# A change to a kernel

A Trainium2 kernel in raw Bass. Each change is traced through the code before it is run; then its result is given, and at the end why.

## The inputs

From the reference program:

~~~python
kernel_name = 'mk_macaron_d1_jaxref_r8_5de910'
_drawn_inputs = setup_inputs
def setup_inputs(seed: int=0):
    np.random.seed(seed)
    _w = jnp.asarray
    def _L0_attn_setup():
        import jax, jax.numpy as jnp
        import numpy as np
        BATCH, SEQ, D_MODEL, STATE_DIM = (8, 256, 128, 128)
        def _cayley_circulant_eigenvalues(a_params, n):
            half_n = n // 2
            a_full = jnp.zeros((n,), dtype=a_params.dtype)
            a_full = a_full.at[1:half_n].set(a_params[:half_n - 1])
            a_full = a_full.at[half_n + 1:].set(-a_params[:half_n - 1][::-1])
            omega = jnp.fft.fft(a_full).imag
            w2 = omega * omega
            denom = 1.0 + w2
            return ((1.0 - w2) / denom + 1j * (-2.0 * omega / denom)).astype(jnp.complex64)
        key = jax.random.key(seed)
        k1, k2, k3, k4 = jax.random.split(key, 4)
        u = jax.random.normal(k1, (BATCH, SEQ, D_MODEL), dtype=jnp.float32)
        a_params = jax.random.normal(k2, (STATE_DIM // 2,), dtype=jnp.float32) * 0.1
        B_w = jax.random.normal(k3, (STATE_DIM, D_MODEL), dtype=jnp.float32) / np.sqrt(D_MODEL).astype(np.float32)
        C_w = jax.random.normal(k4, (D_MODEL, STATE_DIM), dtype=jnp.float32) / np.sqrt(STATE_DIM).astype(np.float32)
        D = jnp.zeros((D_MODEL,), dtype=jnp.float32)
        return {'u': u, 'a_params': a_params, 'B_w': B_w, 'C_w': C_w, 'D': D}
    _L0_attn_in = _L0_attn_setup()
    def _L0_ffn_setup():
        import jax, jax.numpy as jnp
        import numpy as np
        B, S, D = (4, 256, 128)
        E = 8
        F = 512
        T = B * S
        CAP = 160
        key = jax.random.key(seed)
        k1, k2, k3, k4 = jax.random.split(key, 4)
        inputs = jax.random.normal(k1, (B, S, D), dtype=jnp.float32)
        gate_w = jax.random.normal(k2, (D, E), dtype=jnp.float32) / np.sqrt(D)
        w1 = jax.random.normal(k3, (E, D, F), dtype=jnp.float32) / np.sqrt(D)
        w2 = jax.random.normal(k4, (E, F, D), dtype=jnp.float32) / np.sqrt(F)
        return {'inputs': inputs, 'gate_w': gate_w, 'w1': w1, 'w2': w2}
    _L0_ffn_in = _L0_ffn_setup()
    _d = {'L0_attn_u': _L0_attn_in['u'], 'L0_attn_a_params': _L0_attn_in['a_params'], 'L0_attn_B_w': _L0_attn_in['B_w'], 'L0_attn_C_w': _L0_attn_in['C_w'], 'L0_attn_D': _L0_attn_in['D'], 'L0_ffn_gate_w': _L0_ffn_in['gate_w'], 'L0_ffn_w1': _L0_ffn_in['w1'], 'L0_ffn_w2': _L0_ffn_in['w2']}
    _x0 = _d['L0_attn_u']
    _d['L0_attn_u'] = jax.random.normal(jax.random.fold_in(jax.random.key(seed), 1), (8, 512, 128), dtype=_x0.dtype)
    del _x0
    return _d
def setup_inputs(seed=0):
    import zlib
    import numpy as np
    out = dict(_drawn_inputs(seed))
    spreads = {'L0_attn_D': (0.0, 0.8)}
    factors = {}
    for name, (base, spread) in spreads.items():
        noise = np.random.default_rng([zlib.crc32(name.encode()), seed]).standard_normal(out[name].shape)
        drawn = base * np.exp(spread * noise) if base else spread * noise
        out[name] = jnp.asarray(drawn.astype(out[name].dtype))
    for name, factor in factors.items():
        out[name] = (out[name] * factor).astype(out[name].dtype)
    return out
~~~

## The kernel

This version passes the check below. Parts that the changes do not touch are left out, as marked.

~~~python
import concourse.bass as bass
from concourse import mybir
from contextlib import ExitStack
def macaron_moe_ssm_kernel(nc, x_in, x_turned, a_params, b_w, c_w, c_w_turned, d_skip, gate_w, w1, w2,
                           const_center, const_early, const_late, out):
    F32, F16, BF16, I16, I32, U32 = (mybir.dt.float32, mybir.dt.float16, mybir.dt.bfloat16, mybir.dt.int16,
                                     mybir.dt.int32, mybir.dt.uint32)
    ALU, ACT, AX = mybir.AluOpType, mybir.ActivationFunctionType, mybir.AxisListType.X
    NB, SEQ, D = x_in.shape
    E, _, F = w1.shape
    P = 128
    T = NB * SEQ
    TB = SEQ // P
    NG = SEQ // TB
    PITCH = D + E
    NT = T // P
    CAP = 160
    SLOTS = E * CAP
    NS = SLOTS // P
    FC = F // P
    HC = FC // 2
# ... lines 22 to 31 stand in the diff
    ctx = ExitStack()
    with ctx:
        def sb(name, shape, dt=F32):
            return ctx.enter_context(nc.sbuf_tensor(name, shape, dt))
        def sem(name):
            return ctx.enter_context(nc.semaphore(name))
        pair = [ctx.enter_context(nc.psum_tensor(f"pair{i}", [P, 1024], F32)) for i in range(4)]
        bank = [pair[i // 2][:, (i % 2) * 512:(i % 2 + 1) * 512] for i in range(8)]
# ... lines 40 to 42 left out
        at = [0]
        def part(n):
            at[0] += n
# ... lines 46 to 52 stand in the diff
        after_bf = sb("after_bf", [P, P], BF16)
        rev_bf = sb("rev_bf", [P, E], BF16)
        token_half = sb("token_half", [P, NT], F16)
        strip_no = sb("strip_no", [P, NSTRIP, NT], I16)
        place_no = sb("place_no", [P, SW, NT], I16)
        warm_in = sb("warm_in", [P, SEQ], BF16)
        ones_bf = sb("ones_bf", [P, P], BF16)
        restart = [[sb(f"restart{n}_{k}", [P, E, (b1 - b0) * TB], BF16) for k, (b0, b1) in enumerate(PIECES[n])]
# ... lines 61 to 63 left out
        bw = sb("bw", [P, D])
        cw = sb("cw", [P, P])
        cwT = sb("cwT", [P, D + E])
        dsk = sb("dsk", [P, 1])
        gate = sb("gate", [P, E])
        gate_c = sb("gate_c", [P, Q])
        w1s = sb("w1s", [P, E, F])
# ... lines 71 to 77 stand in the diff
        is_top = sb("is_top", [P, NT, E], BF16)
        key = sb("key", [P, NT, E], BF16)
        top_key = sb("top_key", [P, NT])
        chosen = [[sb(f"chosen{n}_{k}", [P, E, (b1 - b0) * TB], BF16) for k, (b0, b1) in enumerate(PIECES[n])]
                  for n in range(2)]
        counted = [[sb(f"counted{n}_{k}", [P, E, (b1 - b0) * TB], BF16) for k, (b0, b1) in enumerate(PIECES[n])]
                   for n in range(2)]
        own_count = sb("own_count", [P, E, NT])
        count = sb("count", [P, NT])
# ... lines 87 to 92 stand in the diff
        hot_tok = sb("hot_tok", [P, NSTRIP, NT], F16)
        unfilled = sb("unfilled", [SW, NSTRIP])
        below = sb("below", [SW, NSTRIP])
        tok_low = sb("tok_low", [SW, NSTRIP])
# ... lines 97 to 102 stand in the diff
        gsd = sb("gsd", [P, NS])
        table_load = sb("table_load", [P, 2])
        grs = sb("grs", [P, NS])
        lg = sb("lg", [P, NS, E])
        lgx = sb("lgx", [P, NS])
        pe_ = sb("prob_e", [P, NS, E])
        psm = sb("prob_sum", [P, NS])
        prc = sb("prob_rc", [P, NS])
        gscale = sb("gscale", [P, NS])
# ... lines 112 to 117 left out
        ct = sb("ct", [P, NG + 1])
        st = sb("st", [P, NG + 1])
# ... lines 120 to 129 left out
        lgs = sb("lgs", [P, NT, E])
# ... lines 131 to 133 left out
        ssd = sb("ssd", [P, 4, TB])
        srs = sb("srs", [P, 2, TB])
# ... lines 136 to 142 stand in the diff
        zc = sb("zc", [P, NG])
# ... lines 144 to 149 stand in the diff
            return rows[b * SEQ:(b + 1) * SEQ, :].rearrange("(p c) d -> p c d", c=TB)
        warm_set, eps_set, place_set, d_center = sem("warm_set"), sem("eps_set"), sem("place_set"), sem("d_center")
        d_early, d_late, d_gate, d_par, d_bw, d_cw, d_cwT, d_dsk = (
            sem(f"d_{n}") for n in ("early", "late", "gate", "par", "bw", "cw", "cwT", "dsk"))
        d_w1 = [sem(f"d_w1_{i}") for i in range(2)]
        d_w2 = [sem(f"d_w2_{i}") for i in range(2)]
        d_xt = [sem(f"d_xt{b}") for b in range(NB)]
        d_x1 = [sem(f"d_x1_{b}") for b in range(NB)]
# ... lines 158 to 163 stand in the diff
        cg_ps, cg_sb, bh_ps, x0_sb, gh_ps, gg_sb = (sem(n) for n in ("cg_ps", "cg_sb", "bh_ps", "x0_sb", "gh_ps",
                                                                      "gg_sb"))
        xj_r, vt_ps, vt_sb, k_ps, k_sb, k0_sb, gate_parts, out_table, turns = (
            sem(n) for n in ("xj_r", "vt_ps", "vt_sb", "k_ps", "k_sb", "k0_sb", "gate_parts", "out_table", "turns"))
        logits = sem("logits")
# ... lines 169 to 190 stand in the diff
        def y_of(b):
            return y_pair(b)[:, :, E:E + 2 * PITCH].rearrange("p h (r c) -> p h r c", c=PITCH)
        def experts_before(j):
            return -(-(j + 1) * P // CAP)
        def tiles_before(e):
            return -(-(e + 1) * CAP // P)
        def steps(text):
            return [(word[0], int(word[1])) for word in text.split()]
        pe_steps = steps("i0 x1 i1 x2 u0 i2 d0 i3 u1 i4 l0 l1 u2 i5 d1 i6 i7 l2 l3 l4 l5 u3 i8 i9 d2 l6 l7 l8 l9 "
# ... lines 200 to 205 left out
        def _(sp):
            sp.dma_start(center[:, :], const_center).then_inc(d_center, 16)
            for b in range(NB):
                sp.dma_start(xt[:, b * SEQ:(b + 1) * SEQ], x_turned[:, b * SEQ:(b + 1) * SEQ]).then_inc(d_xt[b], 16)
            sp.dma_start(bw[:, :], b_w).then_inc(d_bw, 16)
            sp.dma_start(cw[:, :], c_w).then_inc(d_cw, 16)
            sp.dma_start(cwT[:, 0:D], c_w_turned).then_inc(d_cwT, 16)
            sp.dma_start(cl[:, :], const_late).then_inc(d_late, 16)
            for i in range(2):
                h = slice(i * E // 2, (i + 1) * E // 2)
                sp.dma_start(w1s[:, h, :], w1[h].rearrange("e d f -> d e f")).then_inc(d_w1[i], 16)
# ... lines 217 to 229 stand in the diff
        def _(pool):
            links = [0]
            def link(ins):
                links[0] += 1
                ins.then_inc(pool_chain, 1)
                pool.wait_ge(pool_chain, links[0])
# ... lines 236 to 241 left out
            nc.gpsimd.tensor_copy(rev_bf[:, :], rev)
            nc.gpsimd.tensor_copy(before_bf[:, :], before_p)
            nc.gpsimd.tensor_copy(after_bf[:, :], after_p)
            nc.gpsimd.tensor_copy(ident_bf[:, :], ident).then_inc(pool_set, 1)
# ... lines 246 to 288 stand in the diff
            act.dma_start(gate[:, :], gate_w).then_inc(d_gate, 16)
            act.dma_start(ce[:, :], const_early).then_inc(d_early, 16)
# ... lines 291 to 295 left out
            nc.scalar.copy(place_no[:, :, :], iota_place.unsqueeze(2).broadcast_to([P, SW, NT])).then_inc(place_set, 1)
            for k, (b0, b1) in enumerate(TURNED):
                rows = (b1 - b0) * Q
                act.wait_ge(lgT_ps, k + 1)
                nc.scalar.copy(lgT[0:rows, k, :], bank[2 + k][0:rows, :]).then_inc(lgT_sb, 1)
            act.wait_ge(cg_ps, 1)
            nc.scalar.copy(cwT[:, D:D + E], bank[4][:, 0:E]).then_inc(cg_sb, 1)
            act.wait_ge(bh_ps, 1)
            nc.scalar.copy(xj[:, 0, :], bank[6][:, 0:D]).then_inc(x0_sb, 1)
            act.wait_ge(gh_ps, 1)
            nc.scalar.copy(gg[:, :, :], bank[4][:, 0:2 * PITCH].rearrange("p (k c) -> p k c", k=2)).then_inc(gg_sb, 1)
            def copy_w1(e):
                act.wait_ge(w1c_ps, e + 1)
                nc.scalar.copy(w1s[:, e, :], bank[e % 2][:, :]).then_inc(w1c_sb, 1)
# ... lines 310 to 312 left out
            nc.scalar.copy(vt[:, :, :], bank[5][:, :].rearrange("p (j f) -> p j f", j=TB)).then_inc(vt_sb, 1)
            act.wait_ge(k_ps, 1)
            nc.scalar.copy(tab[:, E + PITCH:E + 2 * PITCH], bank[4][:, PITCH:2 * PITCH])
            nc.scalar.copy(tab[:, E + 2 * PITCH:E + 4 * PITCH], bank[6][:, 0:2 * PITCH]).then_inc(k_sb, 1)
            for e in range(E // 2, E):
                copy_w1(e)
            def slots(n):
                def slot_in(j):
                    act.wait_ge(slotT_ps, n * NS + j + 1)
# ... lines 322 to 331 left out
                for kind, i in act_steps:
                    if kind == "i":
                        slot_in(i)
                    elif kind == "g":
                        act.wait_ge(rated, n * NS + NS)
                        nc.scalar.activation(gsd[:, :], gmv[:, :, 1], ACT.Sqrt, bias=eps[:, 0:1]).then_inc(gsd_r, 1)
                        nc.scalar.activation(table_load[:, 1:2], eps[:, 0:1], ACT.Exp)
                    elif kind == "e":
                        act.wait_ge(lg_r, n + 1)
                        nc.scalar.activation(pe_[:, :, :], lg[:, :, :], ACT.Exp).then_inc(pe_r, 1)
# ... lines 342 to 354 stand in the diff
                    act.wait_ge(lag_ps, b - 1)
                nc.scalar.copy(uT[:, b % 2, :], bank[4][:, :]).then_inc(uT_sb, 1)
            def deviation(b):
                act.wait_ge(svar, b + 1)
                if b >= 4:
                    act.wait_ge(y_read, b - 3)
                nc.scalar.activation(ssd[:, b % 4, :], smv[:, b % 2, :, 1], ACT.Sqrt, bias=eps[:, 0:1]).then_inc(ssd_r, 1)
            def normalise(b):
                act.wait_ge(snb_r, b + 1)
                if b >= 2:
                    act.wait_ge(uT_ps, b - 1)
# ... lines 366 to 370 left out
            deviation(1)
            normalise(0)
# ... lines 373 to 379 stand in the diff
                    deviation(i + 2)
                    normalise(i + 2)
            slots(1)
        @block.vector
        def _(dve):
            links = [0]
            def link(ins):
                links[0] += 1
                ins.then_inc(dve_chain, 1)
                dve.wait_ge(dve_chain, links[0])
# ... lines 390 to 446 left out
            def rate(logits_in, t0, wd):
                ts = slice(t0, t0 + wd)
                def by_batch(a):
                    return a.rearrange("p (b c) e -> p b c e", c=TB)
                link(V.reduce_max(top[:, ts].rearrange("p (b c) -> p b c", c=TB), logits_in, axis=AX))
                return V.tensor_tensor(by_batch(is_top[:, ts, :]), logits_in,
                                       by_batch(top[:, ts].unsqueeze(2).broadcast_to([P, wd, E])), ALU.is_equal)
            def choose(n, k, t0, wd):
                first = PIECES[n][k][0] * TB
                ts = slice(t0, t0 + wd)
                link(V.tensor_tensor(key[:, ts, :], is_top[:, ts, :],
                                     rev_bf[:, :].unsqueeze(1).broadcast_to([P, wd, E]), ALU.mult))
                link(V.reduce_max(top_key[:, ts], key[:, ts, :], axis=AX))
                return V.tensor_tensor(chosen[n][k][:, :, t0 - first:t0 - first + wd].rearrange("p e t -> p t e"),
# ... lines 461 to 467 stand in the diff
                        dve.wait_ge(logits, g + 1)
                        nb = g1_ - g0
                        turned = bank[2 + g][:, 0:TB * nb * Q].rearrange("p (c b q) -> p b c q", b=nb, q=Q)
                        ins = rate(turned[:, :, :, 0:E], g0 * TB, nb * TB)
                        if g == 0:
                            link(ins)
                            choose(n, k, g0 * TB, nb * TB)
                    dve.wait_ge(logits, len(TURNED) + 1)
                    link(rate(plain(bank[1], TB), (NB - 1) * TB, TB))
                    t0 = TURNED[-1][0] * TB
# ... lines 478 to 488 stand in the diff
                V.tensor_tensor_scan(counted[n][k][:, :, :].rearrange("p e t -> p (e t)"),
# ... lines 490 to 543 stand in the diff
                    link(V.reciprocal(grs[:, :], gsd[:, :]))
                    dve.wait_ge(slot_logits, n + 1)
                    link(V.tensor_tensor(lg[:, :, :], bank[2][:, 0:NS * E].rearrange("p (t e) -> p t e", e=E),
                                         grs[:, :].unsqueeze(2).broadcast_to([P, NS, E]), ALU.mult))
                    link(V.reduce_max(lgx[:, :], lg[:, :, :], axis=AX))
                    V.tensor_tensor(lg[:, :, :], lg[:, :, :], lgx[:, :].unsqueeze(2).broadcast_to([P, NS, E]),
                                    ALU.subtract).then_inc(lg_r, 1)
# ... lines 551 to 555 left out
                for kind, i in dve_steps:
# ... lines 557 to 560 left out
                    elif kind == "d":
                        dve.wait_ge(eo_ps, n * E + i + 1)
                        V.tensor_copy(eoT[:, i * CAP:(i + 1) * CAP], bank[6 + i % 2][:, 0:CAP]).then_inc(eo_sb, 1)
                    elif kind == "f":
                        half_prob_end()
                    elif kind == "p":
                        if n == 0:
                            powers(ct, st, i, i + 1)
                            if i + 1 == NG.bit_length() - 1:
                                V.memset(z[:, 0:1], 0.0).then_inc(turns, 1)
# ... lines 571 to 585 stand in the diff
            def stats(b):
                dve.wait_ge(d_x1[b], 16)
                for c in range(TB):
                    ins = V.bn_stats(sstat[:, b % 2, c, :], x1[:, b * TB + c, :])
# ... lines 590 to 595 left out
            def shift(b):
                dve.wait_ge(svar, b + 1)
                dve.wait_ge(ssd_r, b + 1)
                if b >= 2:
                    dve.wait_ge(u_r, b - 1)
# ... lines 601 to 629 stand in the diff
                dve.wait_ge(y_ps, b + 1)
                part_of = lgu[:, :, :].rearrange("p (h r) e -> p h r e", h=2)
                sd = ssd[:, b % 4, :].rearrange("p (h r) -> p h r", h=2)
                for r, at_ in enumerate((0, E + 2 * PITCH)):
                    ins = V.tensor_tensor(part_of[:, :, r, :], y_pair(b)[:, :, at_:at_ + E],
                                          sd[:, :, r:r + 1].broadcast_to([P, 2, E]), ALU.mult)
                link(ins)
                V.tensor_tensor(lgs[:, b * TB:(b + 1) * TB, :].rearrange("p (h r) e -> p h r e", h=2),
                                y_of(b)[:, :, :, D:PITCH], part_of, ALU.add).then_inc(y_read, 1)
# ... lines 639 to 642 left out
            for i in range(NB):
                turn_back(i)
                if i + 2 < NB:
# ... lines 646 to 648 left out
                if i >= 1:
                    add_back(i - 1)
# ... lines 651 to 671 stand in the diff
            M = nc.tensor.matmul
            def keep_warm(n, to=4):
                for _ in range(n):
                    M(bank[to][:, :], ones_bf[:, :], warm_in[:, :], start=True, stop=True)
            pe.wait_ge(warm_set, 1)
            keep_warm(6)
            pe.wait_ge(d_center, 16)
            pe.wait_ge(d_gate, 16)
            M(bank[5][:, 0:E], center[:, :], gate[:, :], start=True, stop=True).then_inc(gate_ps, 1)
            keep_warm(2)
            pe.wait_ge(gate_sb, 1)
            def omega():
                pe.wait_ge(d_early, 16)
                pe.wait_ge(d_par, 16)
                M(bank[5][:, E:E + 1], sines[0:P // 2, :], par[:, :], start=True, stop=True).then_inc(omega_ps, 1)
# ... lines 687 to 692 left out
            def turn_logits(k):
                rows = (TURNED[k][1] - TURNED[k][0]) * Q
# ... lines 695 to 700 left out
            def gate_last():
                pe.wait_ge(d_xt[NB - 1], 16)
# ... lines 703 to 706 left out
            def center_w1(e0, e1):
                for e in range(e0, e1):
# ... lines 709 to 712 left out
                    M(bank[e % 2][:, :], center[:, :], w1s[:, e, :], start=True, stop=True).then_inc(w1c_ps, 1)
            def rank(n, k):
                nb = PIECES[n][k][1] - PIECES[n][k][0]
                pe.wait_ge(marked, piece(n, k) + 1)
                if k >= 1:
                    pe.wait_ge(rank_read, piece(n, k - 1) + 1)
                flat = bank[RANKS[n]][:, 0:nb * TB * E]
                q = flat.rearrange("p (e b c) -> p e b c", e=E, c=TB)
                for before in range(k):
                    last = (PIECES[n][before][1] - PIECES[n][before][0]) * TB - 1
                    M(flat.rearrange("p (e t) -> p e t", e=E), ones_bf[:, :],
                      counted[n][before][:, :, last:last + 1].broadcast_to([P, E, nb * TB]),
# ... lines 725 to 757 stand in the diff
                            ins.then_inc(slot_logits, 1)
                    elif kind == "u":
                        pe.wait_ge(slotT_sb, n * NS + tiles_before(i))
                        for half in range(2):
                            if i >= 1:
                                pe.wait_ge(h_sb, n * 2 * E + 2 * (i - 1) + half + 1)
                            for c in range(HC):
                                ch = half * HC + c
                                ins = M(bank[4 + half][:, c * CAP:(c + 1) * CAP],
# ... lines 767 to 779 left out
                    else:
# ... lines 781 to 783 left out
                        if i >= 2:
                            pe.wait_ge(row_sb, n * NS + i - 1)
# ... lines 786 to 794 left out
            M(bank[4][:, 0:E], cw[:, :], gate_c[:, 0:E], start=True, stop=True).then_inc(cg_ps, 1)
            pe.wait_ge(d_late, 16)
            pe.wait_ge(d_bw, 16)
            M(bank[6][:, 0:D], basis_in[:, 0:P], bw[:, :], start=True, stop=True)
            M(bank[6][:, D:2 * D], basis_in[:, P:2 * P], bw[:, :], start=True, stop=True).then_inc(bh_ps, 1)
            pe.wait_ge(cg_sb, 1)
            pe.wait_ge(d_cwT, 16)
            M(bank[4][:, 0:PITCH], basis_out, cwT[:, :], start=True, stop=True)
            M(bank[4][:, PITCH:2 * PITCH], basis_turned, cwT[:, :], start=True, stop=True).then_inc(gh_ps, 1)
# ... lines 804 to 810 stand in the diff
            for k in range(TB):
                ins = nc.tensor.transpose(bank[5][:, k * P:(k + 1) * P], xj[:, k, :], ident)
            ins.then_inc(vt_ps, 1)
            for k in range(TB):
                at_ = k % 2 * PITCH
                ins = M(bank[4 + 2 * (k // 2)][:, at_:at_ + PITCH], xj[:, k, :], gg[:, 0, :], start=True, stop=True)
# ... lines 817 to 822 left out
            def turn_u(b):
                pe.wait_ge(u_r, b + 1)
                if b >= 1:
                    pe.wait_ge(uT_sb, b)
                for c in range(TB):
                    ins = nc.tensor.transpose(bank[4][:, c * P:(c + 1) * P], u[:, b % 2, c, :], ident)
                ins.then_inc(uT_ps, 1)
            def group_sums(b):
                pe.wait_ge(uT_sb, b + 1)
                if b >= 1:
                    pe.wait_ge(va_r, b)
# ... lines 834 to 836 left out
                ins.then_inc(v_ps, 1)
            def within_pairs(b):
                if b >= 2:
                    pe.wait_ge(x2_r, b - 1)
                    pe.wait_ge(y_read, b - 1)
# ... lines 842 to 849 left out
            def within_rest(b):
# ... lines 851 to 856 left out
                M(y[:, 1, E + PITCH:2 * E + 2 * PITCH], ut[3], tab0[:, :], start=False, stop=False,
                  skip_group_check=True).then_inc(lag_ps, 1)
            def read_out(b):
                pe.wait_ge(state_r, b + 1)
# ... lines 861 to 865 left out
                ins.then_inc(y_ps, 1)
            pe.wait_ge(row_sb, NS)
# ... lines 868 to 870 left out
            keep_warm(14, 6)
            turn_u(0)
            for i in range(NB):
                group_sums(i)
                if i >= 1:
                    read_out(i - 1)
                within_pairs(i)
# ... lines 878 to 894 stand in the diff
    eye = np.eye(P)
    k = np.arange(P) % (P // 2)
    rows = np.arange(1, P + 1)
    sines = -2.0 * np.sin(2 * np.pi * ((rows[:, None] * k[None, :]) % P) / P)
    sines[P // 2 - 1:, :] = 0.0
    TB = 4
    t = np.arange(NT)[None, :]
    low = ((t // TB) * P * TB + n[:, None] * TB + t % TB) % (NT * P // 2) + 1.0
    token_code = np.where(np.arange(NT)[None, :] < NT // 2, low, -low)
    early = np.concatenate([
# ... lines 905 to 911 stand in the diff
    alt = (-1.0) ** n
    re_in, im_in = cos, -sin
# ... lines 914 to 916 left out
    late = np.concatenate([re_in, im_in, im_in, -re_in, re_out, im_out, im_out, -re_out], axis=1)
# ... lines 918 to 922 left out
    ins = {n: np.ascontiguousarray(inputs[n]) for n in (
        "L0_attn_u", "L0_attn_a_params", "L0_attn_B_w", "L0_attn_C_w", "L0_attn_D", "L0_ffn_gate_w", "L0_ffn_w1", "L0_ffn_w2")}
# ... lines 925 to 939 left out
~~~

## The check

Each version is built for the chip and then run in the instruction-level simulator with its race detector on. The run must end, and the outputs must be finite and agree with the reference within bounds. A version can fail by a data race, a semaphore race, a deadlock, NaN or inf, wrong values, a read of memory that it has not written, or a refusal by the build. The simulator fills memory that was never written with NaN and refuses most reads of bytes that still belong to an earlier tile.

## Change 1, to the kernel above

~~~diff
--- before.py
+++ after.py
@@ -22,10 +22,11 @@
     Q = 32
     SW = 64
     NSTRIP = SLOTS // SW
-    PIECES = [[(0, NB)], [(0, 3), (3, 6), (6, NB)]]
+    PIECES = [[(0, NB)], [(0, 2), (2, 4), (4, 6), (6, 7), (7, NB)]]
+    RW = D + 2
+    ARRIVE = [(0, 2), (2, 4), (4, 7), (7, NS)]
     TURNED = [(0, 4), (4, NB - 1)]
     HALF = NT // 2
-    ROUTE_FROM = PIECES[1][0][1]
     RANKS = [2, 6]
     SKIP = 2.0 * T
     EPS = 1e-5
@@ -46,7 +47,7 @@
             return ce[:, at[0] - n:at[0]]
         ident, sines = part(P), part(P)
         before_p, after_p = part(P), part(P)
-        rev, iota_place, iota_strip, token_code = part(E), part(SW), part(NSTRIP), part(NT)
+        rev, iota_place, iota_strip, token_code, token_no = part(E), part(SW), part(NSTRIP), part(NT), part(NT)
         basis_in, basis_out, basis_turned = cl[:, 0:2 * P], cl[:, 2 * P:3 * P], cl[:, 3 * P:4 * P]
         ident_bf = sb("ident_bf", [P, P], BF16)
         before_bf = sb("before_bf", [P, P], BF16)
@@ -71,7 +72,7 @@
         w2s = sb("w2s", [P, E, FC, D])
         xt = sb("xt", [P, T])
         x1 = sb("x1", [P, NT, D])
-        x2 = sb("x2", [P, NT, D])
+        x2 = sb("x2", [P, NT, RW])
         xT = sb("xT", [P, 2, SEQ])
         lgT = sb("lgT", [P, 2, SEQ])
         top = sb("top", [P, NT])
@@ -87,6 +88,7 @@
         over = sb("over", [P, NT])
         slot_f = sb("slot_f", [P, NT])
         slot_i = sb("slot_i", [P, NT], I16)
+        slot_u = sb("slot_u", [P, NT], U32)
         split_i = sb("split_i", [P, 2, NT], I16)
         hot_place = sb("hot_place", [P, SW, NT], F16)
         hot_strip = sb("hot_strip", [P, NSTRIP, NT], F16)
@@ -97,6 +99,8 @@
         tok_high = sb("tok_high", [SW, NSTRIP])
         tok = sb("tok", [P, NS], U32)
         xg = sb("xg", [P, NS, D])
+        xs = sb("xs", [P, NS, RW])
+        tok_s = sb("tok_s", [P, NS], U32)
         xcT = sb("xcT", [P, SLOTS])
         gstat = sb("gstat", [P, NS, 6])
         gmv = sb("gmv", [P, NS, 2])
@@ -136,7 +140,6 @@
         snb = sb("snb", [P, 2, TB])
         u = sb("u", [P, 2, TB, D])
         uT = sb("uT", [P, 2, SEQ])
-        vq = sb("vq", [P, NG])
         va = sb("va", [P, NG])
         vb = sb("vb", [P, NG])
         z = sb("z", [P, NG + 1])
@@ -144,6 +147,7 @@
         zs = sb("zs", [P, NG])
         state = sb("state", [P, 2, NG])
         x1_dram = nc.dram_tensor("x1_scratch", [T, D], F32, kind="Internal").ap()
+        slots_dram = nc.dram_tensor("slots_scratch", [SLOTS, RW], F32, kind="Internal").ap()
         x_rows = x_in.rearrange("b s d -> (b s) d")
         out_rows = out.rearrange("b s d -> (b s) d")
         def tiles(rows, b):
@@ -158,6 +162,8 @@
         d_fill = sem("d_fill")
         d_gather = [sem(f"d_gather{j}") for j in range(NS)]
         d_scatter = sem("d_scatter")
+        d_empty, d_push = sem("d_empty"), sem("d_push")
+        d_slots = [sem(f"d_slots{g}") for g in range(len(ARRIVE))]
         d_out = sem("d_out")
         pool_set, pool_chain, dve_chain = sem("pool_set"), sem("pool_chain"), sem("dve_chain")
         gate_ps, gate_sb, omega_ps = sem("gate_ps"), sem("gate_sb"), sem("omega_ps")
@@ -169,22 +175,20 @@
         lgT_ps, lgT_sb = sem("lgT_ps"), sem("lgT_sb")
         def piece(n, k):
             return n * len(PIECES[0]) + k
-        def hot_parts(n, k):
-            t0, t1 = (b * TB for b in PIECES[n][k])
-            return [(t0, (t0 + t1) // 2), ((t0 + t1) // 2, t1)] if n == 0 else [(t0, t1)]
-        def parts_before(n, k):
-            return sum(len(hot_parts(m, j)) for m in range(2) for j in range(len(PIECES[m])) if (m, j) < (n, k))
+        HOT_PARTS = [(0, HALF), (HALF, NT)]
+        def arrival(j):
+            return next(g for g, (j0, j1) in enumerate(ARRIVE) if j0 <= j < j1)
         marked, ranked, rank_read, hot, placed, indexed = (sem(n) for n in ("marked", "ranked", "rank_read", "hot",
                                                                             "placed", "indexed"))
+        empty_set, token_set, slotted, tok_r = (sem(n) for n in ("empty_set", "token_set", "slotted", "tok_r"))
         w1c_ps, w1c_sb = sem("w1c_ps"), sem("w1c_sb")
         rated, slotT_ps, slotT_sb, slot_logits = (sem(n) for n in ("rated", "slotT_ps", "slotT_sb", "slot_logits"))
         gsd_r, lg_r, pe_r = (sem(n) for n in ("gsd_r", "lg_r", "pe_r"))
         h_ps, h_sb, eo_ps, eo_sb, row_ps, row_sb = (sem(n) for n in ("h_ps", "h_sb", "eo_ps", "eo_sb", "row_ps",
                                                                      "row_sb"))
         svar, ssd_r, snb_r, u_r = (sem(n) for n in ("svar", "ssd_r", "snb_r", "u_r"))
-        uT_ps, uT_sb, v_ps, vq_sb, va_r, vb_r, z_r = (sem(n) for n in ("uT_ps", "uT_sb", "v_ps", "vq_sb", "va_r",
-                                                                       "vb_r", "z_r"))
-        zc_r, zs_r, state_r, lag_ps, y_ps, y_read, x2_r = (sem(n) for n in ("zc_r", "zs_r", "state_r", "lag_ps",
+        uT_ps, uT_sb, v_ps, va_r, z_r = (sem(n) for n in ("uT_ps", "uT_sb", "v_ps", "va_r", "z_r"))
+        zs_r, state_r, lag_ps, y_ps, y_read, x2_r = (sem(n) for n in ("zs_r", "state_r", "lag_ps",
                                                                             "y_ps", "y_read", "x2_r"))
         def y_pair(b):
             return pair[b % 2][:, :].rearrange("p (h c) -> p h c", h=2)
@@ -217,13 +221,19 @@
                 for e in range(i * E // 2, (i + 1) * E // 2):
                     sp.dma_start(w2s[:, e, :, :], w2[e].rearrange("(c p) d -> p c d", p=P)).then_inc(d_w2[i], 16)
             sp.dma_start(x1_dram, x_rows).then_inc(d_fill, 16)
+            sp.wait_ge(empty_set, 1)
+            sp.dma_start(slots_dram.rearrange("(j p) c -> p j c", p=P), xs[:, :, :]).then_inc(d_empty, 16)
             sp.wait_ge(d_fill, 16)
             sp.wait_ge(d_scatter, 16 * NS)
             for b in range(NB):
                 sp.dma_start(x1[:, b * TB:(b + 1) * TB, :], tiles(x1_dram, b)).then_inc(d_x1[b], 16)
             for b in range(NB):
                 sp.wait_ge(x2_r, b + 1)
-                sp.dma_start(tiles(out_rows, b), x2[:, b * TB:(b + 1) * TB, :]).then_inc(d_out, 16)
+                sp.dma_start(tiles(out_rows, b), x2[:, b * TB:(b + 1) * TB, 0:D]).then_inc(d_out, 16)
+            sp.wait_ge(d_push, 16 * NT)
+            for g, (j0, j1) in enumerate(ARRIVE):
+                sp.dma_start(xs[:, j0:j1, :], slots_dram[j0 * P:j1 * P, :].rearrange("(j p) c -> p j c", p=P))\
+                    .then_inc(d_slots[g], 16)
             sp.wait_ge(d_out, 16 * NB)
             sp.wait_ge(d_scatter, 16 * NS * 2)
         @block.gpsimd
@@ -246,43 +256,46 @@
             nc.gpsimd.tensor_copy(strip_no[:, :, :], iota_strip.unsqueeze(2).broadcast_to([P, NSTRIP, NT]))
             nc.gpsimd.tensor_copy(token_half[:, :], token_code).then_inc(pool_set, 1)
             nc.gpsimd.memset(xg[:, :, :], 0.0).then_inc(pool_set, 1)
+            link(nc.gpsimd.memset(xs[:, :, :], 0.0))
+            nc.gpsimd.memset(xs[:, :, D:D + 1], SKIP).then_inc(empty_set, 1)
+            nc.gpsimd.memset(x2[:, :, D + 1:RW], 0.0)
+            nc.gpsimd.tensor_copy(x2[:, :, D:D + 1], token_no.unsqueeze(2)).then_inc(token_set, 1)
             pool.wait_ge(gate_sb, 1)
             nc.gpsimd.tensor_copy(eye_gate[:, 0:D], ident)
             nc.gpsimd.tensor_copy(eye_gate[:, D:PITCH], gate_c[:, 0:E])
             nc.gpsimd.tensor_copy(tab[:, 0:E], gate_c[:, 0:E])
             nc.gpsimd.tensor_copy(tab0[:, PITCH:PITCH + E], gate_c[:, 0:E]).then_inc(gate_parts, 1)
-            def gather(n):
-                pool.wait_ge(indexed, n + 1)
+            def gather():
+                pool.wait_ge(indexed, 1)
                 pool.wait_ge(pool_set, 3)
-                if n == 1:
-                    pool.wait_ge(d_out, 16 * NB)
-                    pool.wait_ge(row_sb, NS)
                 for j in range(NS):
-                    pool.indirect_dma_start(xg[:, j, :], None, (x_rows, out_rows)[n],
+                    pool.indirect_dma_start(xg[:, j, :], None, x_rows,
                                             bass.IndirectOffsetOnAxis(ap=tok[:, j:j + 1], axis=0),
                                             bounds_check=T - 1, oob_is_err=False).then_inc(d_gather[j], 16)
             def scatter(n):
-                if n == 0:
-                    pool.wait_ge(d_fill, 16)
+                pool.wait_ge(*((d_fill, 16), (d_out, 16 * NB))[n])
+                if n == 1:
+                    pool.wait_ge(tok_r, 1)
                 for j in range(NS):
                     pool.wait_ge(row_sb, n * NS + j + 1)
                     pool.indirect_dma_start((x1_dram, out_rows)[n],
-                                            bass.IndirectOffsetOnAxis(ap=tok[:, j:j + 1], axis=0),
+                                            bass.IndirectOffsetOnAxis(ap=(tok, tok_s)[n][:, j:j + 1], axis=0),
                                             xnew[:, j, :], None,
                                             bounds_check=T - 1, oob_is_err=False).then_inc(d_scatter, 16)
-            gather(0)
+            def push(k):
+                b0, b1 = PIECES[1][k]
+                pool.wait_ge(slotted, k + 1)
+                pool.wait_ge(x2_r, b1)
+                for t in range(b0 * TB, b1 * TB):
+                    pool.indirect_dma_start(slots_dram, bass.IndirectOffsetOnAxis(ap=slot_u[:, t:t + 1], axis=0),
+                                            x2[:, t, :], None,
+                                            bounds_check=SLOTS - 1, oob_is_err=False).then_inc(d_push, 16)
+            gather()
             scatter(0)
-            pool.wait_ge(turns, 1)
-            for b in range(NB):
-                pool.wait_ge(vq_sb, b + 1)
-                if b >= 1:
-                    pool.wait_ge(z_r, b)
-                nc.gpsimd.tensor_tensor(vb[:, :], vq[:, :], st[:, 0:NG], ALU.mult).then_inc(vb_r, 1)
-                pool.wait_ge(z_r, b + 1)
-                if b >= 1:
-                    pool.wait_ge(state_r, b)
-                nc.gpsimd.tensor_tensor(zc[:, :], z[:, 0:NG], ct[:, 0:NG], ALU.mult).then_inc(zc_r, 1)
-            gather(1)
+            pool.wait_ge(token_set, 1)
+            pool.wait_ge(d_empty, 16)
+            for k in range(len(PIECES[1])):
+                push(k)
             scatter(1)
         @block.scalar
         def _(act):
@@ -342,13 +355,6 @@
                     else:
                         relu(i)
             slots(0)
-            def turned_part(b):
-                act.wait_ge(v_ps, b + 1)
-                if b >= 1:
-                    act.wait_ge(vb_r, b)
-                v = bank[5][:, 0:NG]
-                nc.scalar.copy(vq[0:P // 2, :], v[P // 2:P, :])
-                nc.scalar.copy(vq[P // 2:P, :], v[0:P // 2, :]).then_inc(vq_sb, 1)
             def copy_uT(b):
                 act.wait_ge(uT_ps, b + 1)
                 if b >= 2:
@@ -373,7 +379,6 @@
             copy_uT(0)
             normalise(1)
             for i in range(NB):
-                turned_part(i)
                 if i + 1 < NB:
                     copy_uT(i + 1)
                 if i + 2 < NB:
@@ -461,7 +466,7 @@
                                        key[:, ts, :], top_key[:, ts].unsqueeze(2).broadcast_to([P, wd, E]), ALU.is_equal)
             def plain(a, wd):
                 return a[:, 0:wd * E].rearrange("p (b c e) -> p b c e", c=TB, e=E)
-            def mark(n, k, parts=(True, True)):
+            def mark(n, k):
                 b0, b1 = PIECES[n][k]
                 if n == 0:
                     for g, (g0, g1_) in enumerate(TURNED):
@@ -478,11 +483,8 @@
                     link(choose(n, k, t0, NT - t0))
                 else:
                     wd = (b1 - b0) * TB
-                    if parts[0]:
-                        dve.wait_ge(y_read, b1)
-                        link(rate(lgs[:, b0 * TB:b1 * TB, :].rearrange("p (b c) e -> p b c e", c=TB), b0 * TB, wd))
-                    if not parts[1]:
-                        return
+                    dve.wait_ge(y_read, b1)
+                    link(rate(lgs[:, b0 * TB:b1 * TB, :].rearrange("p (b c) e -> p b c e", c=TB), b0 * TB, wd))
                     link(choose(n, k, b0 * TB, wd))
                 count_up(n, k)
             def count_up(n, k):
@@ -490,54 +492,51 @@
                                      restart[n][k][:, :, :].rearrange("p e t -> p (e t)"),
                                      chosen[n][k][:, :, :].rearrange("p e t -> p (e t)"), 0.0,
                                      ALU.mult, ALU.add).then_inc(marked, 1)
-            def make_hot(n, k, parts=(True, True)):
+            def number(n, k, into):
                 b0, b1 = PIECES[n][k]
                 wd = (b1 - b0) * TB
                 ts = slice(b0 * TB, b1 * TB)
-                if parts[0]:
-                    dve.wait_ge(ranked, piece(n, k) + 1)
-                    if n == 0:
-                        dve.wait_ge(pool_set, 2)
-                        dve.wait_ge(place_set, 1)
-                    rank = bank[RANKS[n]][:, 0:wd * E].rearrange("p (e t) -> p e t", e=E)
-                    V.tensor_tensor(own_count[:, :, ts], rank, chosen[n][k][:, :, :], ALU.mult).then_inc(rank_read, 1)
-                    dve.wait_ge(rank_read, piece(n, k) + 1)
-                    link(V.reduce_sum(count[:, ts], own_count[:, :, ts].rearrange("p e t -> p t e"), axis=AX))
-                    V.tensor_scalar(over[:, ts], count[:, ts], CAP + 0.5, SKIP, ALU.is_gt, ALU.mult)
-                    link(V.scalar_tensor_tensor(slot_f[:, ts], top_key[:, ts], -float(CAP), count[:, ts],
-                                                ALU.mult, ALU.add))
-                    link(V.scalar_tensor_tensor(slot_i[:, ts], slot_f[:, ts], float(SLOTS - 1), over[:, ts],
-                                                ALU.add, ALU.add))
-                    V.tensor_scalar(split_i[:, 0, ts], slot_i[:, ts], SW - 1, None, ALU.bitwise_and)
-                    link(V.tensor_scalar(split_i[:, 1, ts], slot_i[:, ts], SW.bit_length() - 1, None,
-                                         ALU.logical_shift_right))
-                if not parts[1]:
-                    return
-                link(V.tensor_tensor(hot_strip[:, :, ts], split_i[:, 1, ts].unsqueeze(1).broadcast_to([P, NSTRIP, wd]),
-                                     strip_no[:, :, ts], ALU.is_equal))
-                V.tensor_tensor(hot_tok[:, :, ts], hot_strip[:, :, ts],
-                                token_half[:, ts].unsqueeze(1).broadcast_to([P, NSTRIP, wd]), ALU.mult)
-                for t0, t1 in hot_parts(n, k):
+                dve.wait_ge(ranked, piece(n, k) + 1)
+                rank = bank[RANKS[n]][:, 0:wd * E].rearrange("p (e t) -> p e t", e=E)
+                V.tensor_tensor(own_count[:, :, ts], rank, chosen[n][k][:, :, :], ALU.mult).then_inc(rank_read, 1)
+                dve.wait_ge(rank_read, piece(n, k) + 1)
+                link(V.reduce_sum(count[:, ts], own_count[:, :, ts].rearrange("p e t -> p t e"), axis=AX))
+                V.tensor_scalar(over[:, ts], count[:, ts], CAP + 0.5, SKIP, ALU.is_gt, ALU.mult)
+                link(V.scalar_tensor_tensor(slot_f[:, ts], top_key[:, ts], -float(CAP), count[:, ts],
+                                            ALU.mult, ALU.add))
+                return V.scalar_tensor_tensor(into[:, ts], slot_f[:, ts], float(SLOTS - 1), over[:, ts],
+                                              ALU.add, ALU.add)
+            def make_hot():
+                link(number(0, 0, slot_i))
+                dve.wait_ge(pool_set, 2)
+                dve.wait_ge(place_set, 1)
+                V.tensor_scalar(split_i[:, 0, :], slot_i[:, :], SW - 1, None, ALU.bitwise_and)
+                link(V.tensor_scalar(split_i[:, 1, :], slot_i[:, :], SW.bit_length() - 1, None,
+                                     ALU.logical_shift_right))
+                link(V.tensor_tensor(hot_strip[:, :, :], split_i[:, 1, :].unsqueeze(1).broadcast_to([P, NSTRIP, NT]),
+                                     strip_no[:, :, :], ALU.is_equal))
+                V.tensor_tensor(hot_tok[:, :, :], hot_strip[:, :, :],
+                                token_half[:, :].unsqueeze(1).broadcast_to([P, NSTRIP, NT]), ALU.mult)
+                for t0, t1 in HOT_PARTS:
                     V.tensor_tensor(hot_place[:, :, t0:t1],
                                     split_i[:, 0, t0:t1].unsqueeze(1).broadcast_to([P, SW, t1 - t0]),
                                     place_no[:, :, t0:t1], ALU.is_equal).then_inc(hot, 1)
-            def index(n):
+            def index():
                 code = bank[7][0:SW, 0:NSTRIP]
-                dve.wait_ge(placed, n + 1)
+                dve.wait_ge(placed, 1)
                 V.tensor_scalar(unfilled[:, :], code, 0.0, SKIP / (HALF * P), ALU.is_equal, ALU.mult)
                 link(V.tensor_scalar(below[:, :], code, -1.0, -1.0, ALU.mult, ALU.add))
                 V.scalar_tensor_tensor(tok_low[:, :], code, -1.0, below[:, :], ALU.add, ALU.max)
                 link(V.scalar_tensor_tensor(tok_high[:, :], code, 0.0, unfilled[:, :], ALU.is_lt, ALU.add))
-                if n == 1:
-                    dve.wait_ge(d_scatter, 16 * NS)
                 for r in range(P // SW):
                     ins = V.scalar_tensor_tensor(tok[r * SW:(r + 1) * SW, :], tok_high[:, r::P // SW], float(HALF * P),
                                                  tok_low[:, r::P // SW], ALU.mult, ALU.add)
                 ins.then_inc(indexed, 1)
             def slots(n):
+                rows = (xg, xs)[n]
                 def slot_in(j):
-                    dve.wait_ge(d_gather[j], 16 * (n + 1))
-                    link(V.bn_stats(gstat[:, j, :], xg[:, j, :]))
+                    dve.wait_ge(*((d_gather[j], 16), (d_slots[arrival(j)], 16))[n])
+                    link(V.bn_stats(gstat[:, j, :], rows[:, j, 0:D]))
                     V.bn_aggr(gmv[:, j, :], gstat[:, j, :]).then_inc(rated, 1)
                 def half_prob():
                     dve.wait_ge(gsd_r, n + 1)
@@ -571,15 +570,17 @@
                     else:
                         dve.wait_ge(row_ps, n * NS + i + 1)
                         V.scalar_tensor_tensor(xnew[:, i, :], bank[2 + i % 2][:, 0:P],
-                                               gscale[:, i:i + 1], xg[:, i, :], ALU.mult, ALU.add).then_inc(row_sb, 1)
+                                               gscale[:, i:i + 1], rows[:, i, 0:D], ALU.mult, ALU.add).then_inc(row_sb, 1)
+                    if kind == "f" and n == 1:
+                        V.tensor_copy(tok_s[:, :], xs[:, :, D:D + 1].rearrange("p j o -> p (j o)")).then_inc(tok_r, 1)
             V.memset(c1[:, 0:1], 1.0)
             V.memset(s1[:, 0:1], 0.0)
             eigenvalues()
             dve.wait_ge(pool_set, 1)
             mark(0, 0)
-            make_hot(0, 0)
+            make_hot()
             lagged_inputs()
-            index(0)
+            index()
             outward_tables()
             powers(ct, st, 0, 5)
             slots(0)
@@ -601,29 +602,28 @@
                 link(V.reciprocal(srs[:, b % 2, :], ssd[:, b % 4, :]))
                 V.scalar_tensor_tensor(snb[:, b % 2, :], smv[:, b % 2, :, 0], -1.0, srs[:, b % 2, :],
                                        ALU.mult, ALU.mult).then_inc(snb_r, 1)
+            halves = [(slice(P // 2, P), slice(0, P // 2)), (slice(0, P // 2), slice(P // 2, P))]
             def turn_back(b):
-                dve.wait_ge(vq_sb, b + 1)
-                V.tensor_tensor(va[:, :], bank[5][:, 0:NG], ct[:, 0:NG], ALU.mult).then_inc(va_r, 1)
+                dve.wait_ge(v_ps, b + 1)
+                V.tensor_tensor(va[:, :], bank[5][:, 0:NG], ct[:, 0:NG], ALU.mult)
+                for src, dst in halves:
+                    ins = V.tensor_tensor(vb[dst, :], bank[5][src, 0:NG], st[src, 0:NG], ALU.mult)
+                ins.then_inc(va_r, 1)
             def carry(b):
                 dve.wait_ge(va_r, b + 1)
-                dve.wait_ge(vb_r, b + 1)
-                if b >= 1:
-                    dve.wait_ge(zc_r, b)
-                V.tensor_tensor_scan(z[:, 1:NG + 1], va[:, :], vb[:, :], 0.0, ALU.add, ALU.add).then_inc(z_r, 1)
+                V.tensor_tensor_scan(z[:, 1:NG + 1], va[:, :], vb[:, :], 0.0, ALU.add, ALU.subtract).then_inc(z_r, 1)
                 dve.wait_ge(z_r, b + 1)
-                for h in range(2):
-                    src, dst = slice((1 - h) * P // 2, (2 - h) * P // 2), slice(h * P // 2, (h + 1) * P // 2)
-                    ins = V.tensor_tensor(zs[dst, :], z[src, 0:NG], st[src, 0:NG], ALU.mult)
-                ins.then_inc(zs_r, 1)
+                for src, dst in halves:
+                    V.tensor_tensor(zs[dst, :], z[src, 0:NG], st[src, 0:NG], ALU.mult)
+                V.tensor_tensor(zc[:, :], z[:, 0:NG], ct[:, 0:NG], ALU.mult).then_inc(zs_r, 1)
             def turn_forth(b):
                 dve.wait_ge(zs_r, b + 1)
-                dve.wait_ge(zc_r, b + 1)
                 if b >= 2:
                     dve.wait_ge(y_ps, b - 1)
                 V.tensor_tensor(state[:, b % 2, :], zc[:, :], zs[:, :], ALU.add).then_inc(state_r, 1)
             def add_back(b):
                 dve.wait_ge(y_ps, b + 1)
-                V.tensor_tensor(x2[:, b * TB:(b + 1) * TB, :].rearrange("p (h r) d -> p h r d", h=2), y_of(b)[:, :, :, 0:D],
+                V.tensor_tensor(x2[:, b * TB:(b + 1) * TB, 0:D].rearrange("p (h r) d -> p h r d", h=2), y_of(b)[:, :, :, 0:D],
                                 x1[:, b * TB:(b + 1) * TB, :].rearrange("p (h r) d -> p h r d", h=2),
                                 ALU.add).then_inc(x2_r, 1)
             def gate_back(b):
@@ -651,21 +651,16 @@
                     gate_back(i - 1)
                 if i + 2 < NB:
                     shift(i + 2)
-                if i == ROUTE_FROM:
-                    mark(1, 0, (True, False))
-                if i == ROUTE_FROM + 1:
-                    mark(1, 0, (False, True))
-                if i == ROUTE_FROM + 2:
-                    make_hot(1, 0, (True, False))
-                if i == ROUTE_FROM + 3:
-                    make_hot(1, 0, (False, True))
-            mark(1, 1)
+                if i in (2, 4, 6):
+                    mark(1, i // 2 - 1)
+                if i in (3, 5, 7):
+                    number(1, i // 2 - 1, slot_u).then_inc(slotted, 1)
+            mark(1, 3)
             gate_back(NB - 1)
-            mark(1, 2)
+            number(1, 3, slot_u).then_inc(slotted, 1)
+            mark(1, 4)
             add_back(NB - 1)
-            make_hot(1, 1)
-            make_hot(1, 2)
-            index(1)
+            number(1, 4, slot_u).then_inc(slotted, 1)
             slots(1)
         @block.tensor
         def _(pe):
@@ -725,33 +720,34 @@
                       start=(before == 0), stop=False)
                 ends = counted[n][k][:, :, :].rearrange("p e (b c) -> p e b c", c=TB)[:, :, :, TB - 1:TB]
                 M(q, before_bf[:, :], ends.broadcast_to([P, E, nb, TB]), start=(k == 0), stop=False)
-                M(q[:, :, 1:nb, :], after_bf[:, :], ends[:, :, 0:nb - 1, :].broadcast_to([P, E, nb - 1, TB]),
-                  start=False, stop=False)
+                if nb > 1:
+                    M(q[:, :, 1:nb, :], after_bf[:, :], ends[:, :, 0:nb - 1, :].broadcast_to([P, E, nb - 1, TB]),
+                      start=False, stop=False)
                 M(flat, ident_bf[:, :], counted[n][k][:, :, :].rearrange("p e t -> p (e t)"),
                   start=False, stop=True).then_inc(ranked, 1)
-            def place(n, k):
-                for part_no, (t0, t1) in enumerate(hot_parts(n, k)):
-                    pe.wait_ge(hot, parts_before(n, k) + part_no + 1)
+            def place():
+                for part_no, (t0, t1) in enumerate(HOT_PARTS):
+                    pe.wait_ge(hot, part_no + 1)
                     for t in range(t0, t1):
                         ins = M(bank[7][0:SW, 0:NSTRIP], hot_place[:, :, t], hot_tok[:, :, t],
                                 start=(t == 0), stop=(t == NT - 1))
-                if k == len(PIECES[n]) - 1:
-                    ins.then_inc(placed, 1)
+                ins.then_inc(placed, 1)
             def slots(n):
                 for kind, i in pe_steps:
                     if kind == "x":
                         keep_warm(i)
                     elif kind == "i":
-                        pe.wait_ge(d_gather[i], 16 * (n + 1))
+                        pe.wait_ge(*((d_gather[i], 16), (d_slots[arrival(i)], 16))[n])
                         if i >= 2:
                             pe.wait_ge(slotT_sb, n * NS + i - 1)
                         elif n == 0:
                             pe.wait_ge(w1c_sb, E)
-                        nc.tensor.transpose(bank[i % 2][:, 0:P], xg[:, i, :], ident)\
+                        nc.tensor.transpose(bank[i % 2][:, 0:P], (xg, xs)[n][:, i, 0:D], ident)\
                             .then_inc(slotT_ps, 1)
                     elif kind == "l":
                         pe.wait_ge(slotT_sb, n * NS + i + 1)
-                        pe.wait_ge(indexed, n + 1)
+                        if n == 0:
+                            pe.wait_ge(indexed, 1)
                         ins = M(bank[2][:, i * E:(i + 1) * E], xcT[:, i * P:(i + 1) * P], gate_c[:, 0:E],
                                 start=True, stop=True)
                         if i == NS - 1:
@@ -804,7 +800,7 @@
             pe.wait_ge(pool_set, 1)
             rank(0, 0)
             center_w1(0, E // 2)
-            place(0, 0)
+            place()
             pe.wait_ge(xj_r, 1)
             pe.wait_ge(x0_sb, 1)
             pe.wait_ge(gg_sb, 1)
@@ -878,17 +874,16 @@
                 if i + 1 < NB:
                     turn_u(i + 1)
                 within_rest(i)
-                if i == ROUTE_FROM + 2:
-                    rank(1, 0)
-                if i == ROUTE_FROM + 4:
-                    place(1, 0)
-            rank(1, 1)
+                if i in (3, 5, 7):
+                    rank(1, i // 2 - 1)
             read_out(NB - 1)
-            place(1, 1)
-            rank(1, 2)
-            keep_warm(8, 0)
-            place(1, 2)
-            keep_warm(16, 0)
+            rank(1, 3)
+            rank(1, 4)
+            keep_warm(12, 0)
+            pe.wait_ge(slotted, len(PIECES[1]))
+            keep_warm(12, 0)
+            pe.wait_ge(d_push, 16 * NT)
+            keep_warm(4, 0)
             slots(1)
 def shape_constants(np, P, E, SW, NSTRIP, NT):
     n = np.arange(P)
@@ -905,7 +900,7 @@
         eye, sines,
         (n[:, None] < n[None, :]).astype(float), (n[:, None] > n[None, :]).astype(float),
         np.tile(E - np.arange(E), (P, 1)), np.tile(np.arange(SW), (P, 1)), np.tile(np.arange(NSTRIP), (P, 1)),
-        token_code], axis=1)
+        token_code, (t // TB) * P * TB + n[:, None] * TB + t % TB], axis=1)
     q = np.arange(P // 2)
     cos = np.cos(2 * np.pi * ((n[:, None] * q[None, :]) % P) / P)
     sin = np.sin(2 * np.pi * ((n[:, None] * q[None, :]) % P) / P)
~~~

### Trace

1. Hunks in order.
- Constants: `PIECES[1]` has five pieces; `RW` = 130; `ARRIVE` has four groups over NS = 10; NT = 32.
- `token_no` is added to `ce`, with 32 more host columns.
- `x2` widens to RW. `slot_u`, `xs`, `tok_s` and `slots_dram` are new; `vq` goes.
- New semaphores: `d_empty`, `d_push`, `d_slots`, `empty_set`, `token_set`, `slotted`, `tok_r`. `vq_sb`, `vb_r` and `zc_r` go.
- SP: stores empty `xs` to `slots_dram`, stores `x2[..,0:D]`, reloads `xs`.
- Pool: memsets, `push`, one gather, scatter 1 through `tok_s`; the `vb`/`zc` loop goes.
- ACT: `turned_part` goes.
- DVE: `number`, `make_hot`, `index`, `slots` on `xs`, `vb` and `zc` moved here, a new schedule.
- PE: `rank` guard, `place`, transposes of `xs`, a new schedule, `keep_warm(.., 0)`.

2. Space. `xs` adds 10·130·4 = 5200 bytes, `x2` adds 256, `vq` frees 512. The total cannot be formed from the printed lines. Semaphores: ten added, three removed.

3. Is `xs` initialised in order? `link` orders the zero memset before the SKIP memset, which raises `empty_set`. SP waits on it before the store. Pool waits for `d_empty` 16 before pushing. The reload follows `d_push` 512 = 16·32, all pushes, hence also the store that read `xs`. `x2` columns 128 and 129 are disjoint writes. Only the second raises `token_set`. The Trainium skill (GPSIMD Engine Reference) says each core handles its own partitions instruction after instruction, so the column 129 memset precedes the copy on every partition. Pool waits on `token_set` before pushing.

4. Pushes. Piece k waits for `slotted` k+1 and `x2_r` b1 (2, 4, 6, 7, 8). `slot_u` slices are disjoint per piece. Indices are E·… slot numbers, unique per token; overflow gets +8192 > SLOTS−1 = 1279 and is skipped. Empty rows keep token 8192 > T−1 and are skipped by scatter 1. `token_no` = b·512 + p·4 + c matches `tiles`, "(p c) d". The DRAM side of the `xs` transfers carries the `(j p)` rearrange, so SBUF partitions come from dim 0.

5. Waits removed from ACT: `v_ps`, `vb_r`. DVE `turn_back` now waits on `v_ps` b+1 itself. `group_sums(b)` waits on `va_r` b, raised by the last of the three bank 5 reads. `vb` is rewritten in `turn_back(b+1)` after DVE waited on `z_r` b+1 in `carry(b)`. `zc` and `zs` are rewritten in `carry(b+1)` while `turn_forth(b)` read them with increment `state_r`. The old code had that same-engine write-after-read on `zs` too, but that proves nothing alone. Here `carry(b+1)` waits on `z_r` b+2 from a scan issued later on the in-order DVE queue, which closes it. `z` is rewritten by scan b+1 after `turn_forth(b)` waited on `zs_r` b+1, now raised by the last `z` read.

6. Pool's `wait_ge(turns, 1)` goes. `ct` and `st` are DVE-written, and later DVE links follow before `turn_back(0)`; `slots(0)` continues with waits on the chain. New operand: PSUM `bank[5][src]` with SBUF `st[src]`, output on the other half. One PSUM input is legal, and the inputs share a start partition.

7. Sign. The old `vb[dst]` = v[src]·st[dst], added. The new is v[src]·st[src], subtracted: (state + va) − vb. This is equal when st on the upper half is minus st on the lower half. `k = arange(P) % 64` and the `im_in, -re_in` layout fit an antisymmetric table, but lines 390–446 that build `st` are left out.

8. Deadlock in the routing schedule? DVE `mark(1,0)` at i=2 needs `y_read` 2, from `gate_back(1)` earlier in that trip. PE `rank(1,0)` runs at the end of trip 3, needing `marked` 2. DVE `number(1,0)` at the end of its trip 3 needs `ranked` 2. PE trip 3 needs `va_r` 3, `state_r` 3, `x2_r` 2, `y_read` 2 and `u_r` 5. `u_r` 5 needs `shift(4)`, issued at DVE trip 2. All precede. Trips 5 and 7 repeat the pattern, with `rank_read` 2 and 3 coming from trips 3 and 5. Tail: DVE `mark(1,3)` needs `y_read` 7 (trip 7). `gate_back(7)` needs `read_out(7)`, which needs only `state_r` 8. `rank(1,3)` needs `marked` 5 and `rank_read` 4, both available. `rank(1,4)` needs `marked` 6, after `number(1,3)`. No cycle appears. For nb = 1 the guarded matmul is skipped and `ident_bf` still stops the group.

9. Bank 6 is rewritten by rank k only after `rank_read` of piece k−1. `count`, `over`, `slot_f` and `top_key` slices are disjoint per piece.

10. `keep_warm(12, 0)` writes bank 0, half of pair 0, which is `y_pair` of even batches. Batch 6 is last read by `add_back(6)` and `gate_back(6)` in trip 7. PE has waited on `marked` 6, raised later on DVE, so those reads are done. Batch 7 sits in banks 2 and 3. The old code had the same bank; the `marked` wait closes it.

11. The PE wait `indexed` n+1 is dropped for n = 1. The "l" step writes bank 2, which `add_back(7)` and `gate_back(7)` read. PE waits on `slotted` 5, raised by `number(1,4)`, issued after `add_back(7)` on the in-order DVE queue and after several links. The `d_push` 512 wait also implies `x2_r` 8. Banks 2 and 3 are free.

12. The DVE wait `d_scatter` 160 in `index(1)` is dropped. It protected `tok`, no longer rewritten. Did it also protect `xnew`, read by scatter 0 and rewritten in `slots(1)`? DVE waits on `d_x1[b]`, whose loads SP issued after `d_scatter` 160. That chain orders it.

13. `tok_s`. The copy at step "f" reads all of `xs` column 128. "f" follows `pe_r`, downstream of `gsd`, which needs `rated` 20, so DVE has waited on all four `d_slots`. Scatter 1 waits on `tok_r` 1, `d_out` 128 and `row_sb` 11 to 20. The `dve_steps` string is left out; `xnew` writes need `gscale`, so "f" comes before them. The fp32 to U32 conversion of values up to 8192 is exact.

14. Semaphore counts. `d_push`, `d_out`, `d_empty` and each `d_slots[g]` are waited on only at their full totals. `hot` waits 1 and 2 come from one engine. `arrival` maps 0–1, 2–3, 4–6 and 7–9. ACT `slot_in` reads PSUM after `slotT_ps`; its remaining lines are left out. SP order: stores wait on `x2_r`, then `d_push`, with nothing circular, since scatter 0 precedes the pushes on Pool.

15. `token_no` is read from `ce` on Pool after the existing reads of `token_code` from the same tile. The width of `ce` is declared in lines 40–42, left out. Those lines are unchanged by the diff, so a hard-coded width would break the slice; whether it comes from `const_early`'s shape is not printed.

16. Weighing. No printed line gives a fault on any schedule. The open points are the sign of `st`, the width of `ce`, and the pair of Pool writes to `x2` covered by one increment. The riskiest new access is the reload into `xs` and its use, closed by `sp.wait_ge(d_push, 16 * NT)` and the `d_slots` waits. The forecast is a pass, with a race on the unlinked column 129 memset the likeliest alternative.

Verdict before the run: it passes the check (chance of passing: 66 in 100).

### Result

The version passed the check. It also gave the right result on a Trainium2 chip.

## Why change 1 passed

A near version read memory that it had not written, or went out of bounds:

~~~text
RuntimeError: Attempt to read data for sbuf tensor x2 (id: 36) accessed memory that's partially uninitialized
~~~

From that version to this one:

~~~diff
--- before.py
+++ after.py
@@ -259,4 +259,5 @@
             link(nc.gpsimd.memset(xs[:, :, :], 0.0))
             nc.gpsimd.memset(xs[:, :, D:D + 1], SKIP).then_inc(empty_set, 1)
+            nc.gpsimd.memset(x2[:, :, D + 1:RW], 0.0)
             nc.gpsimd.tensor_copy(x2[:, :, D:D + 1], token_no.unsqueeze(2)).then_inc(token_set, 1)
             pool.wait_ge(gate_sb, 1)
~~~

`x2` widens from D = 128 to RW = 130 columns, and `push` sends whole rows: `x2[:, t, :]` is the source of the indirect DMA into `slots_dram`. Every column therefore needs a writer before the first push. `add_back` writes `0:D`, the Pool copy of `token_no` writes `D:D + 1`, and column 129 has one writer only, `nc.gpsimd.memset(x2[:, :, D + 1:RW], 0.0)`. Pool then passes `pool.wait_ge(token_set, 1)` before pushing; the increment sits on the copy that follows the memset.

The near version lacks that memset, and its message names `x2` as partially uninitialized: 129 of 130 columns were written. The message names no instruction; among the printed lines the push is the only reader of column 129, since the SP store reads only `0:D`. The rule is the check's refusal to read unwritten bytes, and the code gives the row width. The base kernel had no such exposure, because `add_back` filled all D columns of `x2`.

Column 129 is padding. After the reload, the printed lines read `xs` only at `0:D` and `D:D + 1`, so on a chip the stale column would likely ride along unused (not run). The chip run of this version also gave the right result.

The trace in hindsight. The forecast was right. Step 3 decided it: it named the writers of columns 128 and 129 and the `token_set` wait, though it treated column 129 as an ordering question. Step 16 picked the `xs` reload as riskiest, not the full-width push read.

Steps recounted:
- Step 2, "three removed": `vq_sb`, `vb_r`, `zc_r` is three and ten added is right; this holds.
- Step 8, "PE trip 3 needs `va_r` 3": `group_sums(3)` waits on `va_r` 3, raised by `turn_back(2)`, and `turn_back(3)` is not required, so it holds.

No step of the trace was found false.

Steps 7, 13, 14 and 15 rested on left-out lines. The result settles the sign of `st`, the width of `ce` and the unlinked memset.

To carry over. When a buffer is widened with extra or padding columns and a DMA reads whole rows of it, list a writer for every column, padding included, ordered before the first such DMA.
